# A change to a kernel

A Trainium2 kernel in Tile for eight cores. Each change is traced through the code before it is run; then its result is given, and at the end why.

## The inputs

From the reference program:

~~~python
kernel_name = 'mk_seq_postln_d1_jaxref_r8_69b791'
~~~

The reference program's inputs, by name, type and shape, before any split over the cores:

~~~text
L0_attn_x: bfloat16 [1, 1024, 256]
L0_attn_wq: bfloat16 [256, 256]
L0_attn_wk: bfloat16 [256, 64]
L0_attn_wv: bfloat16 [256, 64]
L0_attn_wo: bfloat16 [256, 256]
L0_ffn_router_weight: bfloat16 [16, 256]
L0_ffn_router_bias: bfloat16 [16]
L0_ffn_gate_up_proj: bfloat16 [16, 256, 512]
L0_ffn_gate_up_proj_bias: bfloat16 [16, 512]
L0_ffn_down_proj: bfloat16 [16, 256, 256]
L0_ffn_down_proj_bias: bfloat16 [16, 256]
~~~

## The kernel

This version passes the check below.

~~~python
import numpy as np
import ml_dtypes
from concourse import bass, mybir
from concourse.libnrt import PhysicalAddress, get_dma_mask_from_physical, logical_to_physical_core_id
F32 = mybir.dt.float32
BF16 = mybir.dt.bfloat16
ALU = mybir.AluOpType
ACTF = mybir.ActivationFunctionType
AX = mybir.AxisListType
ENG = mybir.EngineType
NEG = -30000.0
EPS = 1e-5
def input_shard_spec():
    return {}
def _tables():
    bf = ml_dtypes.bfloat16
    inv = 1.0 / 10000.0 ** (np.arange(0, 8, 2) / 8.0)
    pos = np.arange(192)[None, :] * inv[np.arange(8) % 4][:, None]
    cos, sin = np.cos(pos), np.sin(pos)
    ssin = sin.copy()
    ssin[:4] *= -1.0
    s = 1.0 / np.sqrt(8.0)
    tq = np.concatenate([cos, sin, cos, -ssin], 0)[:, 64:] * s
    tk = np.concatenate([cos, sin, ssin, cos], 0)
    tab = np.tile(np.concatenate([tq, tk], 1), (4, 1)).astype(np.float32)
    ident = np.eye(128).astype(bf)
    m = np.arange(32)
    band = lambda q, k: np.where((k >= q) & (k <= q + 64), 0.0, NEG)
    kk = np.concatenate([np.arange(32), np.arange(64, 96)])
    parts = np.zeros((8, 32, 640))
    parts[:, :, 0:128] = np.tile(np.eye(32), (1, 4))
    parts[:, :, 128:192] = band(m[:, None], kk[None, :])
    for hf in range(2):
        parts[:, :, 192 + 128 * hf : 320 + 128 * hf] = band(m[:, None] + 32 * hf, np.arange(128)[None, :])
    parts[0, 0, 448:480] = NEG
    parts[0, 1, 480:512] = NEG
    parts[:, 0, 576:640] = 1.0
    parts[:, 1, 576:608] = 1.0
    masks = np.tile(parts, (1, 4, 1)).reshape(8 * 128, 640)
    sel = np.zeros((8, 32, 4, 128))
    for r in range(4):
        sel[:, r, r] = 1.0
    sel[0, 4, :, 0:64] = NEG
    sel = np.tile(sel.reshape(8, 32, 512), (1, 4, 1)).reshape(8 * 128, 512)
    dcol = np.zeros((32, 16))
    dcol[0:16] = np.eye(16)
    dcol[16] = 1.0
    dcol = np.tile(dcol, (4, 1))
    return tab, np.concatenate([ident, dcol], 1).astype(bf), masks.astype(bf), sel.astype(bf)
def kernel(tc, ins, outs):
    nc = tc.nc
    x, wq, wk, wv, wo = (ins["L0_attn_" + n] for n in ("x", "wq", "wk", "wv", "wo"))
    rw, rb, gup, gub, dnp, dnb = (
        ins["L0_ffn_" + n]
        for n in ("router_weight", "router_bias", "gate_up_proj", "gate_up_proj_bias", "down_proj", "down_proj_bias")
    )
    out = outs[0]
    tab_d, ident_d, masks_d, sel_d = (
        nc.inline_tensor(a, name=n) for a, n in zip(_tables(), ("ropetab", "identtab", "masktab", "seltab"))
    )
    xf = x[0]
    pid_sp = nc.sync.partition_id()
    with (
        tc.sbuf_pool(name="one", bufs=1) as one,
        tc.sbuf_pool(name="rot", bufs=3) as rot,
        tc.psum_pool(name="ps", bufs=1) as ps,
    ):
        def bank(tag, shape, dtype, name):
            return ps.tile(shape, dtype, name=name, tag=tag)
        recv = one.tile([128, 8, 256], BF16, name="recv")
        mine = one.tile([128, 256], BF16, name="mine")
        cc_cm = tc.collective(replica_groups=[list(range(8))], shared_outs=[recv[:]], sems=1)
        cc = cc_cm.__enter__()
        ms = tc.manual_schedule(engines={ENG.PE, ENG.Activation, ENG.DVE, ENG.SP, ENG.Pool})
        ms.__enter__()
        def T(shape, dtype, name):
            return one.tile(shape, dtype, name=name)
        x_own = T([128, 256], BF16, "x_own")
        x_halo = T([64, 256], BF16, "x_halo")
        wq_s = T([128, 2, 256], BF16, "wq_s")
        wk_s = T([128, 2, 64], BF16, "wk_s")
        wv_s = T([128, 2, 64], BF16, "wv_s")
        idn = T([128, 144], BF16, "idn")
        ident, dcol = idn[:, 0:128], idn[:, 128:144]
        tabq = T([128, 128], F32, "tabq")
        tabk = T([128, 192], F32, "tabk")
        msk = T([128, 640], BF16, "msk")
        sel = T([128, 4, 128], BF16, "sel")
        wo_s = T([128, 2, 256], BF16, "wo_s")
        rw_s = T([16, 256], BF16, "rw_s")
        gub_s = T([128, 512], BF16, "gub_s")
        dnb_s = T([16, 256], BF16, "dnb_s")
        rb_s = T([1, 16], BF16, "rb_s")
        nc.scalar.dma_start(out=wq_s[:], in_=wq.rearrange("(k p) n -> p k n", p=128))
        nc.scalar.dma_start(out=idn[:], in_=ident_d[:, :])
        nc.scalar.dma_start(out=wk_s[:], in_=wk.rearrange("(k p) n -> p k n", p=128))
        nc.scalar.preload_act_table_set("natural_log_exp_and_others")
        nc.sync.dma_start(out=x_own[:], in_=xf[bass.ds(pid_sp * 128, 128), :])
        nc.sync.dma_start(out=x_halo[:], in_=xf[bass.ds((pid_sp * 128 + 960) % 1024, 64), :])
        nc.gpsimd.dma_start(out=tabq[:], in_=tab_d[:, 0:128])
        nc.gpsimd.dma_start(out=tabk[:], in_=tab_d[:, 128:320])
        nc.gpsimd.dma_start(out=wv_s[:], in_=wv.rearrange("(k p) n -> p k n", p=128))
        nc.sync.dma_start(out=msk[:], in_=masks_d[bass.ds(pid_sp * 128, 128), :])
        nc.sync.dma_start(out=sel[:], in_=sel_d[bass.ds(pid_sp * 128, 128), :].rearrange("p (r k) -> p r k", r=4))
        nc.gpsimd.dma_start(out=wo_s[:], in_=wo.rearrange("(k p) n -> p k n", p=128))
        nc.gpsimd.dma_start(out=rw_s[:], in_=rw[:, :])
        nc.gpsimd.dma_start(out=dnb_s[:], in_=dnb[:, :])
        nc.gpsimd.dma_start(out=rb_s[:], in_=rb[:].unsqueeze(0))
        scr = T([128, 512], BF16, "scr")
        nc.vector.memset(scr[:], 0.0)
        GRP = {(i, j): (i, 0, 4) for i in range(2) for j in range(4)}
        NM = {g: T([128, g[2] - g[1], 32], BF16, "NM%d%d" % g[:2]) for g in sorted(set(GRP.values()))}
        for t in NM.values():
            nc.vector.memset(t[:], 0.0)
            nc.vector.memset(t[0:64, :, 4:5], 1.0)
        eps_t = T([128, 1], F32, "eps_t")
        nc.vector.memset(eps_t[:], EPS)
        one_r = T([1, 128], BF16, "one_r")
        nc.vector.memset(one_r[:], 1.0)
        nc.vector.memset(gub_s[:], 0.0)
        nc.vector.memset(gub_s[:].rearrange("p (n two) -> p n two", two=2)[:, :, 1:2], 1.0)
        Va = T([128, 2, 8, 32], BF16, "Va")
        nc.gpsimd.memset(Va[:], 1.0)
        gu_t, dn_t = [], []
        for e in range(0, 16, 2):
            g = T([128, 2, 2, 512], BF16, f"gu{e}")
            d = T([128, 2, 2, 256], BF16, f"dn{e}")
            gu_t.append(g)
            dn_t.append(d)
            nc.sync.dma_start(out=g[:], in_=gup[e : e + 2].rearrange("e (p k) n -> p e k n", p=128))
            if e == 2:
                for b in range(4):
                    nc.sync.dma_start(out=gub_s[32 * b : 32 * b + 16, :], in_=gub[:, :])
            nc.sync.dma_start(out=d[:], in_=dnp[e : e + 2].rearrange("e (c p) n -> p e c n", p=128))
        def warm(dst, n, start=True):
            for _ in range(n):
                nc.tensor.matmul(
                    dst, scr[:, 0:128], scr[:, 0 : dst.shape[-1]], start=start, stop=True, skip_group_check=True
                )
        wm = bank("H", [128, 512], F32, "wm")
        warm(wm[:], 6)
        Wq4 = T([128, 2, 2, 4, 4, 4, 8], BF16, "Wq4")
        wq_v = wq_s[:].rearrange("p k (i j r d) -> p (k i) r j d", i=2, j=4, d=8)
        Wq4v = Wq4[:].rearrange("p k i r j s d -> p (k i) r j s d")
        Wk4 = T([128, 2, 8, 4, 8], BF16, "Wk4")
        wk_v = wk_s[:].rearrange("p k (g d) -> p (k g) d", d=8)
        Wk4v = Wk4[:].rearrange("p k g s d -> p (k g) s d")
        for s in range(4):
            nc.vector.tensor_copy(Wq4v[:, :, :, :, s, :], wq_v)
        nc.vector.tensor_copy(Wk4v[:, :, 0:2, :], wk_v.unsqueeze(2).to_broadcast([128, 16, 2, 8]))
        nc.vector.tensor_copy(Wk4v[:, :, 2:4, 0:4], wk_v[:, :, 4:8].unsqueeze(2).to_broadcast([128, 16, 2, 4]))
        nc.vector.tensor_copy(Wk4v[:, :, 2:4, 4:8], wk_v[:, :, 0:4].unsqueeze(2).to_broadcast([128, 16, 2, 4]))
        xo_p = bank("G", [128, 2, 128], BF16, "xo_p")
        for kc in range(2):
            nc.tensor.transpose(xo_p[:, kc, :], x_own[:, kc * 128 : kc * 128 + 128], ident)
        xT = T([128, 2, 192], BF16, "xT")
        xTo = T([128, 2, 128], BF16, "xTo")
        xTh = T([128, 2, 64], BF16, "xTh")
        nc.vector.tensor_copy(xTo[:], xo_p[:])
        nc.scalar.copy(xT[:, :, 64:192], xTo[:])
        xh_p = bank("F", [128, 2, 64], BF16, "xh_p")
        for kc in range(2):
            nc.tensor.transpose(xh_p[:, kc, :], x_halo[:, kc * 128 : kc * 128 + 128], ident[0:64, 0:64])
        nc.vector.tensor_copy(xTh[:], xh_p[:])
        nc.scalar.copy(xT[:, :, 0:64], xTh[:])
        identT, mq, hk = msk[:, 0:128], msk[:, 128:192], msk[:, 576:640]
        mt = msk[:, 192:448].rearrange("p (h k) -> p h k", h=2)
        hq = msk[:, 448:576]
        pj = [slice(32 * j, 32 * j + 32) for j in range(4)]
        sq, sqt, st = {}, {}, {}
        def sq_masks(i, js, tags):
            for j, tg in zip(js, tags):
                sqt[i, j] = bank(tg, [128, 512], F32, "sq")
                sq[i, j] = sqt[i, j][:, 0:384].rearrange("p (r k) -> p r k", r=4)
            for j in js:
                nc.tensor.matmul(
                    sq[i, j].rearrange("p r (t k) -> p r t k", k=32)[:, :, 0::2, :], identT[pj[j], :],
                    mq[pj[j], :].rearrange("p (t k) -> p t k", t=2).unsqueeze(1).to_broadcast([32, 4, 2, 32]),
                    start=True, stop=False, skip_group_check=True,
                )
            for j in js:
                p2 = slice(32 * j, 32 * j + 2)
                nc.tensor.matmul(
                    sq[i, j][:, :, 0:64], hq[p2, :], hk[p2, :].unsqueeze(1).to_broadcast([2, 4, 64]),
                    start=False, stop=False, skip_group_check=True,
                )
        def sq_scores(i, js):
            for r in range(4):
                for j in js:
                    for b in range(4):
                        nc.tensor.matmul(
                            sq[i, j][32 * b : 32 * b + 32, r, :], Qs[i][pj[j], r, 32 * b : 32 * b + 32],
                            Ks[i][pj[j], 32 * b : 32 * b + 96],
                            start=False, stop=(r == 3), skip_group_check=True, tile_position=(32 * j, 32 * b),
                        )
        def reduce(i, j):
            nc.vector.tensor_reduce(
                out=NM[GRP[i, j]][:, j - GRP[i, j][1], 0:4], in_=sq[i, j], axis=AX.X, op=ALU.max, negate=True
            )
        def st_masks(i, js, tags):
            for j, tg in zip(js, tags):
                st[i, j] = bank(tg, [128, 2, 4, 64], F32, "st")
            for hf in range(2):
                for j in js:
                    nc.tensor.matmul(
                        st[i, j][:].rearrange("p b r q -> p (b r) q")[:, :, 32 * hf : 32 * hf + 32], mt[pj[j], hf, :],
                        identT[pj[j], 0:32].unsqueeze(1).to_broadcast([32, 8, 32]),
                        start=(hf == 0), stop=False, skip_group_check=True,
                    )
        def st_scores(i, js):
            for b in range(2):
                for j in js:
                    nc.tensor.matmul(
                        st[i, j][:, b], Ks[i][pj[j], 64 * b : 64 * b + 128], Qs[i][pj[j], :, 64 * b : 64 * b + 64],
                        start=False, stop=False, skip_group_check=True,
                    )
        def st_shift(i, js):
            for r in range(4):
                for j in js:
                    nc.tensor.matmul(
                        st[i, j][:, :, r, :], sel[pj[j - GRP[i, j][1]], r, :],
                        NTs[GRP[i, j]][pj[j - GRP[i, j][1]], :].rearrange("p (b q) -> p b q", b=2),
                        start=False, stop=(r == 3), skip_group_check=True,
                    )
        def exp(i, j):
            Ps[i, j] = T([128, 2, 4, 64], BF16, f"Ps{i}{j}")
            nc.scalar.activation(Ps[i, j][:], st[i, j][:], ACTF.Exp)
        def av(i, j):
            for r in range(4):
                for b in range(2):
                    nc.tensor.matmul(
                        o_p[i][64 * b : 64 * b + 64, 4 * j + r, :], Ps[i, j][:, b, r, :],
                        Va[:, b, 4 * i + j, :], start=True, stop=True, skip_group_check=True,
                    )
        Ps, o_p, NTs = {}, {}, {}
        Ks = [T([128, 192], BF16, f"Ks{i}") for i in range(2)]
        Qs = [T([128, 4, 128], BF16, f"Qs{i}") for i in range(2)]
        def proj_k(i, dst):
            for kc in range(2):
                w = Wk4[:, kc, 4 * i : 4 * i + 4].rearrange("p g s d -> p (g s d)")
                for c0, c1, t in ((0, 64, xTh), (64, 192, xTo)):
                    nc.tensor.matmul(
                        dst[:, c0:c1], w, t[:, kc, :], start=(kc == 0 and c0 == 0), stop=(kc == 1),
                        skip_group_check=True,
                    )
        def proj_q(i, rs, dst):
            for n, r in enumerate(rs):
                for kc in range(2):
                    w = Wq4[:, kc, i, r].rearrange("p j s d -> p (j s d)")
                    nc.tensor.matmul(
                        dst[:, n, :], w, xTo[:, kc, :], start=(kc == 0), stop=(kc == 1), skip_group_check=True
                    )
        def tq(n):
            return tabq[:].unsqueeze(1).to_broadcast([128, n, 128])
        q0a = bank("E", [128, 2, 128], F32, "q0a")
        q0b = bank("G", [128, 2, 128], F32, "q0b")
        k0 = bank("F", [128, 192], F32, "k0")
        proj_q(0, (0, 1), q0a)
        proj_k(0, k0[:])
        proj_q(0, (2, 3), q0b)
        nc.vector.tensor_tensor(out=Qs[0][:, 0:2], in0=q0a[:], in1=tq(2), op=ALU.mult)
        nc.vector.tensor_tensor(out=Ks[0][:], in0=k0[:], in1=tabk[:], op=ALU.mult)
        nc.vector.tensor_tensor(out=Qs[0][:, 2:4], in0=q0b[:], in1=tq(2), op=ALU.mult)
        sq_masks(0, [0, 1, 2, 3], "ABCD")
        q1 = bank("E", [128, 4, 128], F32, "q1")
        proj_q(1, range(4), q1)
        nc.vector.tensor_tensor(out=Qs[1][:], in0=q1[:], in1=tq(4), op=ALU.mult)
        sq_scores(0, [0, 1, 2, 3])
        kv = bank("H", [128, 320], F32, "kv")
        proj_k(1, kv[:, 0:192])
        for b in range(2):
            for kc in range(2):
                nc.tensor.matmul(
                    kv[:, 192 + 64 * b : 256 + 64 * b], xT[:, kc, 64 * b : 64 * b + 128], wv_s[:, kc, :],
                    start=(kc == 0), stop=(kc == 1), skip_group_check=True,
                )
        def shift_t(g, tag):
            n = 32 * (g[2] - g[1])
            nt = bank(tag, [n, 128], BF16, "nt")
            nc.tensor.transpose(nt[:], NM[g][:].rearrange("p j c -> p (j c)"), ident)
            NTs[g] = T([n, 128], BF16, "NTs%d%d" % g[:2])
            return lambda: nc.vector.tensor_copy(NTs[g][:], nt[:])
        def sq_warm(i, j, n):
            warm(sqt[i, j][:, 384:512], n, False)
        nc.scalar.copy(Va[:, :, :, 0:8], kv[:, 192:320].rearrange("p (b g d) -> p b g d", b=2, d=8))
        reduce(0, 0)
        nc.vector.tensor_tensor(out=Ks[1][:], in0=kv[:, 0:192], in1=tabk[:], op=ALU.mult)
        reduce(0, 1)
        reduce(0, 2)
        reduce(0, 3)
        wm1 = bank("E", [128, 512], F32, "wm1")
        warm(wm1[:], 4)
        sq_masks(1, [0, 1, 2, 3], "EFGH")
        sq_scores(1, [0, 1, 2, 3])
        st_masks(0, [0, 1, 2], "ABC")
        st_scores(0, [0, 1, 2])
        nt_copy = shift_t((0, 0, 4), "D")
        reduce(1, 0)
        nt_copy()
        sq_warm(1, 3, 4)
        st_shift(0, [0, 1, 2])
        reduce(1, 1)
        reduce(1, 2)
        reduce(1, 3)
        st_masks(0, [3], "D")
        st_scores(0, [3])
        st_shift(0, [3])
        for j in range(4):
            exp(0, j)
        st_masks(1, [0, 1, 2], "EFG")
        nt_copy = shift_t((1, 0, 4), "A")
        nt_copy()
        st_scores(1, [0, 1, 2])
        st_masks(1, [3], "H")
        st_scores(1, [3])
        st_shift(1, [0, 1, 2, 3])
        o_p[0] = bank("B", [128, 16, 32], F32, "o0")
        for j in range(4):
            av(0, j)
        for j in range(4):
            exp(1, j)
        at_t = bank("D", [128, 512], F32, "at_p")
        at_p = at_t[:, 0:256]
        nc.tensor.matmul(at_p, ident, x_own[:], start=True, stop=False, skip_group_check=True)
        o_p[1] = bank("A", [128, 16, 32], F32, "o1")
        def at_warm(n):
            warm(at_t[:, 256:512], n, False)
        OT = [T([128, 128], BF16, f"OT{i}") for i in range(2)]
        def norm(i):
            rden = rot.tile([128, 16], F32, name="rden")
            nc.vector.reciprocal(rden[:], o_p[i][:, :, 8])
            On = T([128, 16, 8], BF16, f"On{i}")
            nc.vector.tensor_tensor(
                out=On[:], in0=o_p[i][:, :, 0:8], in1=rden[:].unsqueeze(2).to_broadcast([128, 16, 8]), op=ALU.mult
            )
            return On
        def proj_t(i, On, tag):
            ot_p = bank(tag, [128, 128], BF16, "ot_p")
            nc.tensor.transpose(ot_p[:], On[:].rearrange("p h d -> p (h d)"), ident)
            nc.vector.tensor_copy(OT[i][:], ot_p[:])
        def proj_o(i):
            nc.tensor.matmul(at_p, OT[i][:], wo_s[:, i, :], start=False, stop=(i == 1), skip_group_check=True)
        at_warm(1)
        On0 = norm(0)
        av(1, 0)
        av(1, 1)
        rwT = T([128, 2, 16], BF16, "rwT")
        rwv = rw_s[:].rearrange("e (p k) -> e k p", k=2)
        rwt_p = bank("C", [128, 2, 16], BF16, "rwt_p")
        for kc in range(2):
            nc.tensor.transpose(rwt_p[:, kc, :], rwv[:, kc], ident[0:16, 0:16])
        proj_t(0, On0, "E")
        av(1, 2)
        at_warm(1)
        av(1, 3)
        nc.scalar.copy(rwT[:], rwt_p[:])
        proj_o(0)
        at_warm(4)
        On1 = norm(1)
        proj_t(1, On1, "F")
        at_warm(2)
        proj_o(1)
        G, SETS, PE_BIAS = {}, ("EF", "GH", "AB"), (0, 1)
        gubv = gub_s[:].rearrange("p (c n two) -> p two c n", c=2, two=2)
        def gu_banks(p):
            G[p] = [bank(t, [128, 2, 2, 128], F32, f"gu_p{p}") for t in SETS[p % 3]]
        def bias():
            for p in PE_BIAS:
                gu_banks(p)
            for c in range(2):
                for p in PE_BIAS:
                    for k in range(2):
                        row = slice(64 * p + 32 * k, 64 * p + 32 * k + 17)
                        nc.tensor.matmul(
                            G[p][k][:, c], gubv[row, k, c],
                            dcol[row, 2 * p : 2 * p + 2].unsqueeze(2).to_broadcast([17, 2, 128]),
                            start=(c == 0), stop=False, skip_group_check=True,
                        )
        def gu_half(p, ty, logits=False):
            gw = gu_t[p][:].rearrange("p e k (c n two) -> p e k two c n", c=2, two=2)
            for ee in range(2):
                for kc in range(2):
                    if logits and ee == 0:
                        nc.tensor.matmul(lg, x2T[kc], rwT[:, kc, :], start=False, stop=(kc == 1), skip_group_check=True)
                    for c in range(2):
                        nc.tensor.matmul(
                            G[p][ty][:, c, ee], gw[:, ee, kc, ty, c], x2T[kc],
                            start=(p not in PE_BIAS and ee == 0 and kc == 0 and c == 0),
                            stop=(c == 1 and kc == 1), skip_group_check=True,
                        )
        def gate_up(p, logits=False):
            if p not in PE_BIAS:
                gu_banks(p)
            gu_half(p, 1, logits)
            gu_half(p, 0)
        def layernorm(dst, src):
            st6 = rot.tile([128, 6], F32, name="st6")
            nc.vector.bn_stats(st6[:], src)
            mv = rot.tile([128, 2], F32, name="mv")
            nc.vector.bn_aggr(mv[:], st6[:])
            rstd = rot.tile([128, 1], F32, name="rstd")
            nc.scalar.activation(rstd[:], mv[:, 1:2], ACTF.Ln, bias=eps_t[:])
            nc.scalar.activation(rstd[:], rstd[:], ACTF.Exp, scale=-0.5)
            cen = rot.tile([128, 256], F32, name="cen")
            nc.vector.tensor_scalar(out=cen[:], in0=src, scalar1=mv[:, 0:1], scalar2=None, op0=ALU.subtract)
            nc.vector.tensor_scalar(out=dst, in0=cen[:], scalar1=rstd[:], scalar2=None, op0=ALU.mult)
        x2 = T([128, 256], BF16, "x2")
        x2v = x2[:].rearrange("t (p k) -> t k p", k=2)
        bias()
        wm2 = bank("B", [128, 512], F32, "wm2")
        warm(wm2[:], 5)
        layernorm(x2[:], at_p)
        nc.scalar.preload_act_table_set("silu_and_others")
        lg_t = bank("C", [128, 80], F32, "lg")
        lg, gb_p = lg_t[:, 0:16], lg_t[:, 16:80].rearrange("p (a c e) -> p a c e", a=2, c=2)
        nc.tensor.matmul(lg, one_r[:], rb_s[:], start=True, stop=False, skip_group_check=True)
        for ty in range(2):
            for c in range(2):
                nc.tensor.matmul(
                    gb_p[:, ty, c], gubv[0:16, ty, c], ident[0:16, 0:16], start=False, stop=True, skip_group_check=True
                )
        x2T = []
        for kc in range(2):
            x2t_p = bank("AB"[kc], [128, 128], BF16, "x2t_p")
            nc.tensor.transpose(x2t_p[:], x2v[:, kc], ident)
            t = T([128, 128], BF16, f"x2T{kc}")
            nc.vector.tensor_copy(t[:], x2t_p[:])
            x2T.append(t[:])
        y_t = bank("D", [128, 512], F32, "y_p")
        y_p, sct_p = y_t[:, 0:256], y_t[0:16, 256:384]
        nc.tensor.matmul(y_p, ident, x2[:], start=True, stop=False, skip_group_check=True)
        gate_up(0, logits=True)
        gbT = T([128, 2, 16], F32, "gbT")
        ubT = T([128, 2, 16], F32, "ubT")
        nc.scalar.activation(gbT[:], gb_p[:, 0], ACTF.Copy, scale=1.702)
        nc.scalar.activation(ubT[:], gb_p[:, 1], ACTF.Copy, bias=1.0)
        gate_up(1)
        SILU_MAX = 1.702 * 7.0 / (1.0 + np.exp(-1.702 * 7.0))
        gs, uu, gc, uc, us, aa = {}, {}, {}, {}, {}, {}
        ACT_UP = {5: (1,), 6: (1,), 7: (0, 1)}
        def rt(name):
            return rot.tile([128, 2, 256], BF16, name=name)
        def psum_of(p, ty):
            return G[p][ty][:].rearrange("p c e t -> p c (e t)")
        def act_biased(p, ty, dst, cs):
            for ee in range(2):
                for c in cs:
                    e = 2 * p + ee
                    nc.scalar.activation(
                        dst[:, c, 128 * ee : 128 * ee + 128], G[p][ty][:, c, ee], ACTF.Identity if ty else ACTF.Silu,
                        bias=(ubT if ty else gbT)[:, c, e : e + 1], scale=1.0 if ty else 1.702,
                    )
        def act_u(p):
            uu[p] = rt("uu")
            if p in PE_BIAS:
                nc.scalar.copy(uu[p][:], psum_of(p, 1))
            else:
                act_biased(p, 1, uu[p], ACT_UP.get(p, ()))
        def act_g(p):
            gs[p] = rt("gs")
            if p in PE_BIAS:
                nc.scalar.activation(gs[p][:], psum_of(p, 0), ACTF.Silu, scale=1.702)
            else:
                act_biased(p, 0, gs[p], (0, 1))
        def dve_u(p):
            c0, c1 = 0, 2 - len(ACT_UP.get(p, ()))
            if c1:
                nc.vector.tensor_tensor(
                    out=uu[p][:, c0:c1].rearrange("p c (e t) -> p c e t", e=2), in0=G[p][1][:, c0:c1],
                    in1=ubT[:, c0:c1, 2 * p : 2 * p + 2].unsqueeze(3).to_broadcast([128, c1, 2, 128]), op=ALU.add,
                )
        def clip_u(p):
            uc[p] = rt("uc")
            nc.vector.tensor_scalar(out=uc[p][:], in0=uu[p][:], scalar1=-6.0, scalar2=8.0, op0=ALU.max, op1=ALU.min)
        def clip_g(p, t=slice(0, 256)):
            if t.start == 0:
                gc[p] = rt("gc")
            nc.vector.tensor_scalar(
                out=gc[p][:, :, t], in0=gs[p][:, :, t], scalar1=SILU_MAX, scalar2=1.0 / 1.702, op0=ALU.min, op1=ALU.mult
            )
        def score(p, eng):
            t, o = ((sB[0], 0), (sB[1], 0), (sB[2], 0), (sB[2], 2))[p] if p < 4 else (sBd, 2 * p - 8)
            us[p] = rt("us")
            eng.tensor_tensor(
                out=us[p][:], in0=uc[p][:],
                in1=t[:, o : o + 2, :].rearrange("p e t -> p (e t)").unsqueeze(1).to_broadcast([128, 2, 256]),
                op=ALU.mult,
            )
        def prod(p, t=slice(0, 256)):
            if t.start == 0:
                aa[p] = T([128, 2, 256], BF16, f"aa{p}")
            nc.vector.tensor_tensor(out=aa[p][:, :, t], in0=gc[p][:, :, t], in1=us[p][:, :, t], op=ALU.mult)
        def down(p):
            for ee in range(2):
                for c in range(2):
                    nc.tensor.matmul(
                        y_p, aa[p][:, c, 128 * ee : 128 * ee + 128], dn_t[p][:, ee, c, :], start=False,
                        stop=(p == 7 and ee == 1 and c == 1), skip_group_check=True,
                    )
        lgs = T([128, 16], F32, "lgs")
        nc.vector.tensor_copy(lgs[:], lg)
        top = T([128, 8], F32, "top")
        nc.vector.max(top[:], lgs[:])
        htop = T([128, 1], F32, "htop")
        nc.vector.tensor_scalar(out=htop[:], in0=top[:, 0:1], scalar1=-0.5, scalar2=None, op0=ALU.mult)
        th = T([128, 16], F32, "th")
        act_u(0)
        nc.scalar.activation(th[:], lgs[:], ACTF.Tanh, bias=htop[:], scale=0.5)
        keep = T([128, 16], F32, "keep")
        nc.vector.tensor_scalar(out=keep[:], in0=lgs[:], scalar1=top[:, 3:4], scalar2=None, op0=ALU.is_ge)
        den = T([128, 16], F32, "den")
        nc.vector.tensor_scalar(out=den[:], in0=th[:], scalar1=-1.0, scalar2=1.0, op0=ALU.mult, op1=ALU.add)
        num = T([128, 16], F32, "num")
        nc.vector.scalar_tensor_tensor(
            out=num[:], in0=th[:], scalar=1.0, in1=keep[:], op0=ALU.add, op1=ALU.mult
        )
        nc.vector.reciprocal(den[:], den[:])
        exm = T([128, 16], F32, "exm")
        ssum = T([128, 1], F32, "ssum")
        nc.vector.scalar_tensor_tensor(
            out=exm[:], in0=num[:], scalar=1.0, in1=den[:], op0=ALU.mult, op1=ALU.mult, accum_out=ssum[:]
        )
        nc.vector.reciprocal(ssum[:], ssum[:])
        sc = T([128, 16], BF16, "sc")
        nc.vector.tensor_scalar(out=sc[:], in0=exm[:], scalar1=ssum[:], scalar2=None, op0=ALU.mult)
        sB = [T([128, n, 128], BF16, f"sB{k}") for k, n in enumerate((2, 2, 4))]
        sBd = T([128, 8, 128], BF16, "sBd")
        sc_d = nc.dram_tensor("sc_d", [8, 128], BF16)
        def score_mm(dst, e0, n, start):
            for e in range(n):
                nc.tensor.matmul(
                    dst[:, 128 * e : 128 * e + 128], sc[:, e0 + e : e0 + e + 1].to_broadcast([128, 128]), ident,
                    start=start, stop=True, skip_group_check=True,
                )
        def score_cp(k, src):
            nc.scalar.copy(sB[k][:].rearrange("p e t -> p (e t)"), src)
        act_g(0)
        act_u(1)
        act_g(1)
        gu_banks(2)
        gu_half(2, 1)
        sb0 = y_t[:, 256:512]
        score_mm(sb0, 0, 2, False)
        sb1 = bank("C", [128, 512], F32, "sb1")
        score_mm(sb1, 2, 2, True)
        sct_p = sb1[0:16, 256:384]
        nc.tensor.matmul(sct_p, sc[:], ident, start=True, stop=True, skip_group_check=True)
        score_cp(0, sb0)
        score_cp(1, sb1[:, 0:256])
        scT = T([16, 128], BF16, "scT")
        nc.scalar.copy(scT[:], sct_p)
        clip_u(0)
        clip_g(0)
        clip_u(1)
        clip_g(1)
        gu_half(2, 0)
        nc.sync.dma_start(out=sc_d[:, :], in_=scT[8:16, :])
        nc.sync.dma_start(out=sBd[:], in_=sc_d[:, :].unsqueeze(0).to_broadcast([128, 8, 128]))
        score(1, nc.gpsimd)
        act_u(2)
        dve_u(2)
        gu_banks(3)
        gu_half(3, 1)
        sb2 = bank("C", [128, 512], F32, "sb2")
        score_mm(sb2, 4, 4, True)
        act_g(2)
        score_cp(2, sb2[:])
        gu_half(3, 0)
        score(0, nc.vector)
        prod(0)
        clip_u(2)
        score(2, nc.gpsimd)
        prod(1)
        clip_g(2)
        act_g(3)
        act_u(3)
        down(0)
        dve_u(3)
        clip_u(3)
        score(3, nc.gpsimd)
        clip_g(3)
        prod(2)
        gate_up(4)
        act_u(4)
        act_g(4)
        down(1)
        for p in (4, 5, 6):
            dve_u(p)
            clip_u(p)
            score(p, nc.gpsimd)
            prod(p - 1)
            gate_up(p + 1)
            act_u(p + 1)
            clip_g(p)
            act_g(p + 1)
        clip_u(7)
        score(7, nc.vector)
        prod(6)
        for t in (slice(0, 128), slice(128, 256)):
            clip_g(7, t)
            prod(7, t)
        nc.tensor.matmul(y_p, scT[:], dnb_s[:], start=False, stop=False, skip_group_check=True)
        for p in range(2, 8):
            down(p)
        nc.scalar.preload_act_table_set("natural_log_exp_and_others")
        layernorm(mine[:], y_p)
        nc.scalar.dma_start(out=out[0, 0:128, :], in_=mine[:])
        ms.__exit__(None, None, None)
        for arm in tc.SwitchCoreId([ENG.Pool, ENG.SP]):
            rank = arm.logical % 8
            if rank == 0:
                cc.wait_entry_barrier(synchronizes=[recv[:]])
                n = 0
                for r in range(1, 8):
                    src = logical_to_physical_core_id(arm.logical + r, arm.node_id_4)
                    n += bin(get_dma_mask_from_physical(src, int(arm) % 128)).count("1")
                cc.wait_inc(cc.sems[0], n, acquire=[recv[:]])
                nc.sync.dma_start(
                    out=out[0, 128:1024, :].rearrange("(r p) n -> p r n", p=128), in_=recv[:, 1:8, :]
                )
            else:
                dst = logical_to_physical_core_id(arm.logical - rank, arm.node_id_4)
                pa = PhysicalAddress.from_phys(dst, node_id=arm.node_id_4)
                cc.remote_dma(
                    recv[:, rank, :], mine[:], remote_sem=cc.sems[0], pid=pa.pnc, routing_id=pa.rid,
                    dma_engine_mask=get_dma_mask_from_physical(int(arm) % 128, dst),
                )
        cc_cm.__exit__(None, None, None)
~~~

## The check

Each version is built for the chip and then run in the instruction-level simulator with its race detector on. The run must end, and the outputs must be finite and agree with the reference within bounds. A version can fail by a data race, a semaphore race, a deadlock, NaN or inf, wrong values, a read of memory that it has not written, or a refusal by the build. The simulator fills memory that was never written with NaN and refuses most reads of bytes that still belong to an earlier tile. Tile gives a tile its slot at its first write; tiles of one tag take their slots in the order in which the code first writes them, while other ready work may be reordered; a deadlock over slots is found when the kernel is built.

## Change 1, to the kernel above

~~~diff
--- before.py
+++ after.py
@@ -437,7 +437,7 @@
         gate_up(1)
         SILU_MAX = 1.702 * 7.0 / (1.0 + np.exp(-1.702 * 7.0))
         gs, uu, gc, uc, us, aa = {}, {}, {}, {}, {}, {}
-        ACT_UP = {5: (1,), 6: (1,), 7: (0, 1)}
+        ACT_UP = {4: (1,), 5: (1,), 7: (0, 1)}
         def rt(name):
             return rot.tile([128, 2, 256], BF16, name=name)
         def psum_of(p, ty):
@@ -539,23 +539,23 @@
         act_g(1)
         gu_banks(2)
         gu_half(2, 1)
+        sb1 = bank("C", [128, 512], F32, "sb1")
+        sct_p = sb1[0:16, 256:384]
+        nc.tensor.matmul(sct_p, sc[:], ident, start=True, stop=True, skip_group_check=True)
+        scT = T([16, 128], BF16, "scT")
+        nc.scalar.copy(scT[:], sct_p)
+        nc.sync.dma_start(out=sc_d[:, :], in_=scT[8:16, :])
+        nc.sync.dma_start(out=sBd[:], in_=sc_d[:, :].unsqueeze(0).to_broadcast([128, 8, 128]))
         sb0 = y_t[:, 256:512]
         score_mm(sb0, 0, 2, False)
-        sb1 = bank("C", [128, 512], F32, "sb1")
-        score_mm(sb1, 2, 2, True)
-        sct_p = sb1[0:16, 256:384]
-        nc.tensor.matmul(sct_p, sc[:], ident, start=True, stop=True, skip_group_check=True)
+        score_mm(sb1, 2, 2, False)
         score_cp(0, sb0)
         score_cp(1, sb1[:, 0:256])
-        scT = T([16, 128], BF16, "scT")
-        nc.scalar.copy(scT[:], sct_p)
         clip_u(0)
         clip_g(0)
         clip_u(1)
         clip_g(1)
         gu_half(2, 0)
-        nc.sync.dma_start(out=sc_d[:, :], in_=scT[8:16, :])
-        nc.sync.dma_start(out=sBd[:], in_=sc_d[:, :].unsqueeze(0).to_broadcast([128, 8, 128]))
         score(1, nc.gpsimd)
         act_u(2)
         dve_u(2)
~~~

### Trace

1. The hunks in order.
   - `ACT_UP`: pair 4 gains ACT column 1 and pair 6 loses it. This touches `uu` (pool `rot`, three slots), `G[4][1]` and `G[6][1]`.
   - `sb1` (tag "C") is taken earlier, and the `sct_p` matmul into `sb1[0:16, 256:384]` becomes its first writer. The `scT` copy and the two `sc_d`/`sBd` DMAs follow it.
   - `score_mm(sb1, 2, 2, True)` becomes `False`; it still writes `sb1[:, 0:256]`.
   - The old places of the transposed matmul, the copy and the DMAs are deleted.

2. Does each half of `uu` still have one writer? For p=4, `act_u(4)` writes c=1 and `dve_u(4)` has `c1 = 2 - 1 = 1`, so it writes c=0. For p=6, ACT writes nothing and `c1 = 2`, so DVE writes both. For p=7, `c1 = 0` and ACT writes both. `clip_u` therefore reads only written bytes.

3. Slots of `uu`: 0,1,2 take the three slots, then 3 follows 0, 4 follows 1, 5 follows 2, 6 follows 3 and 7 follows 4. The first write of uu4 is now on ACT and needs `clip_u(1)`, which precedes it on DVE and does not depend on ACT's later work. The first write of uu6 is `dve_u(6)`, ahead of `act_u(7)` in the code. No cycle forms. For p=4, ACT and DVE both read bank G[4][1], and Tile orders a same-bank pair of engines, so this closes.

4. Moved reads: `sc` is written by DVE before the matmul, and `sc_d` and `sBd` are declared before the hunk. `scT[8:16]` is read by the first DMA after `nc.scalar.copy(scT[:], sct_p)`. The copy reads columns 256:384, which the `sct_p` matmul has written. Both DMAs keep their order through `sc_d`, which Tile tracks.

5. Does PE/ACT ordering on bank C deadlock? `score_mm(sb1, ...)` waits for the scT copy. That copy waits for `act_g(1)` and the `sct_p` matmul, and both of their PE producers are earlier. It drains.

6. Can `score_mm(sb1, 2, 2, False)` rely on clear written-bits? The only `start=True` on this tile is now the matmul with stationary `sc[:]`, [128,16], so M=16 and its output covers partitions 0-15. The Trainium skill's PSUM page gives the zero region as the whole 2 KiB bank times the 32-partition quadrants written: ⌈16/32⌉·32 = 32. Bits are cleared on partitions 0-31 only.

7. What state do partitions 32-127 of bank C hold? The previous tile on tag "C" is `lg_t`. `nc.tensor.matmul(lg, one_r[:], rb_s[:], start=True, ...)` has M=128, so it cleared all four quadrants and set columns 0:16. The `gb_p` matmuls, `start=False` and M=128, then set columns 16:80. The accumulating `lg` matmuls keep 0:16 set. No matmul with `start=True` covers quadrants 1-3 of bank C between those and `score_mm`: gate/up pairs 0 to 2 use E, F, G, H, A, B, and `sb0` is in D.

8. `score_mm` on sb1 runs e=0 into columns 0:128 and e=1 into 128:256, on 128 partitions. On partitions 0-31 all bits there are clear, so both overwrite. On partitions 32-127, columns 0:80 are set, so expert 2's scores for tokens 0-79 are added to stale logits and biases. Columns 80:256 are clear and overwrite correctly.

9. Does anything hide this? `score_cp(1, sb1[:, 0:256])` copies the sums into `sB[1]`. `score(1, nc.gpsimd)` multiplies `uc[1]` by them, then `prod(1)` and `down(1)` add to `y_p`. A token whose expert 2 score should be 0 gets a finite weight equal to a logit or bias on 96 of 128 hidden rows.

10. Contrast with `sb0`, also `start=False`: `nc.tensor.matmul(y_p, ident, x2[:], start=True, ...)` has M=128, clears all of bank D and writes only columns 0:256, so 256:512 overwrite. That one is sound.

11. Weighing: the stale accumulation is certain on every schedule. The stale values are finite, so no NaN arises, and no race or cycle was found. The accumulating matmul does consume an earlier tile's bytes, so a refusal as a stale read is the second possibility. ACT reads the bytes only after `score_mm` has written them. The forecast is finite wrong outputs for tokens 0-79.

Verdict before the run: it gives wrong values (chance of passing: 8 in 100).

### Result

The version read memory that it had not written, or went out of bounds.

~~~text
concourse.bass_interp.WorkerFailure: Worker process crashed during simulation: 1 (exit code 1), 2 (exit code 1), 3 (exit code 1), 4 (exit code 1), 5 (exit code 1), 6 (exit code 1), 7 (exit code 1), 8 (exit code 1)
Worker 1 raised RuntimeError: Attempt to read data for psum tensor sb1_757 (id: 45) accessed memory that's potentially conflicting with
- lg_660 (line 69, id: 39)
(The other workers' errors are in this exception's `raised`, and on stderr.)
~~~

## Trying a fix

Steps 6 to 8 found it, and step 11 named this refusal: `score_mm(sb1, 2, 2, False)` reads as `sb1_757` what `lg_660` left on partitions 32-127. The repair must clear all four quadrants; `True` on these 128-partition matmuls does so.

~~~diff
--- before.py
+++ after.py
@@ -549,5 +549,5 @@
         sb0 = y_t[:, 256:512]
         score_mm(sb0, 0, 2, False)
-        score_mm(sb1, 2, 2, False)
+        score_mm(sb1, 2, 2, True)
         score_cp(0, sb0)
         score_cp(1, sb1[:, 0:256])
~~~

Both `sb1` score matmuls now overwrite, so no byte of `lg` is read. Their clears reach the bits of columns 256:384 but not the data, and nothing accumulates there later, so the `scT` copy stays sound. `sb0` keeps its clear bits from `y_p`. The remaining risk is a fault in the moved `ACT_UP` column or the earlier DMAs that the refusal hid; the slot order of `uu` shows no cycle, so that risk is small. Chance of passing: 93 in 100.

The patched version passed the check.

The run confirms that the `True` on `score_mm(sb1, 2, 2, True)` cures the refusal, though the patched version was not run on a chip. The try's "must clear all four quadrants" asks too much: the `sct_p` matmul has already cleared partitions 0-31, so quadrants 1-3 would do. The earlier transposed matmul, copy and DMAs and the new `ACT_UP` stay; no run tested `ACT_UP` alone. No other place to mend shows.

## Why change 1 failed

By the Trainium skill's PSUM page a `start=True` matmul clears written-bits only in the quadrants that it writes. An accumulate onto a set bit reads the old sum, so a reused bank whose bits are still set needs a clear over every quadrant in which a `start=False` matmul is meant to overwrite, unless zeros were written there first. Before the change, the 128-partition `score_mm(sb1, 2, 2, True)` came first and supplied it.

A chip would be harmed: by the page's rule it would silently add stale logits and biases to expert 2's scores (not run).

The trace in hindsight. Steps 6 to 8 reach the real cause. Step 11 went wrong: it names "a refusal as a stale read" only as "the second possibility" and forecasts finite wrong outputs. Its support, "ACT reads the bytes only after `score_mm` has written them", looks at the wrong reader, since an accumulating matmul must itself read the old sum.

The stated check "refuses most reads of bytes that still belong to an earlier tile", and this read is one of them, so the run stops at that matmul, before `score_cp(1, sb1[:, 0:256])` and before outputs are compared. The trace took "finite" to mean that the values would reach the comparison. The patched version's pass agrees with the cause in those steps.

To carry over. When a change makes a narrower matmul the only `start=True` writer of a reused PSUM bank, compare the quadrants it clears with those that later accumulating matmuls write. Unless the new tile has itself written there first, count each accumulate onto bits that an earlier tile left set as a read of that tile, which this simulator refuses before any values are compared.
